# A change to a kernel

A Trainium2 kernel in raw Bass. Each change is traced through the code before it is run; then its result is given, and at the end why.

## The inputs

The reference program's inputs, by name, type and shape:

~~~text
x: float32 [4, 256, 256]
ctx_1024: float32 [4, 4096, 256]
mask_Bx1xSxS2_if1: int32 [4, 1, 256, 4096]
L0_xattn_Wv: float32 [16, 16]
L0_xattn_Wk: float32 [16, 16]
L0_xattn_Wq: float32 [16, 16]
L0_xattn_Wo: float32 [256, 256]
L0_xattn_bo: float32 [256]
L0_attn_Wq: float32 [256, 256]
L0_attn_bq: float32 [256]
L0_attn_Wk: float32 [256, 256]
L0_attn_bk: float32 [256]
L0_attn_Wv: float32 [256, 256]
L0_attn_bv: float32 [256]
L0_attn_Wo: float32 [256, 256]
L0_attn_bo: float32 [256]
L0_ffn_Wg: float32 [256, 8]
L0_ffn_We: float32 [256, 256]
L0_ffn_be: float32 [256]
L1_xattn_w_q: float32 [256, 256]
L1_xattn_w_k: float32 [256, 256]
L1_xattn_w_v: float32 [256, 256]
L1_attn_norm_w: float32 [256]
L1_attn_norm_b: float32 [256]
L1_attn_fwd_in_proj_w: float32 [512, 128]
L1_attn_fwd_conv_w: float32 [256, 1, 4]
L1_attn_fwd_conv_b: float32 [256]
L1_attn_fwd_x_proj_w: float32 [40, 256]
L1_attn_fwd_dt_proj_w: float32 [256, 8]
L1_attn_fwd_dt_proj_b: float32 [256]
L1_attn_fwd_A_log: float32 [256, 16]
L1_attn_fwd_D: float32 [256]
L1_attn_fwd_out_proj_w: float32 [128, 256]
L1_attn_bwd_in_proj_w: float32 [512, 128]
L1_attn_bwd_conv_w: float32 [256, 1, 4]
L1_attn_bwd_conv_b: float32 [256]
L1_attn_bwd_x_proj_w: float32 [40, 256]
L1_attn_bwd_dt_proj_w: float32 [256, 8]
L1_attn_bwd_dt_proj_b: float32 [256]
L1_attn_bwd_A_log: float32 [256, 16]
L1_attn_bwd_D: float32 [256]
L1_attn_bwd_out_proj_w: float32 [128, 256]
L1_ffn_tile_sigs: float32 [8, 256]
L1_ffn_W: float32 [8, 256, 256]
L1_ffn_b: float32 [8, 256]
~~~

## The kernel

This version passes the check below. Parts that the changes do not touch are left out, as marked.

~~~python
from contextlib import ExitStack
import concourse.bass as bass
from concourse import mybir
ALU = mybir.AluOpType
ACT = mybir.ActivationFunctionType
AX = mybir.AxisListType
F32 = mybir.dt.float32
BF16 = mybir.dt.bfloat16
I32 = mybir.dt.int32
U32 = mybir.dt.uint32
P = 128
B, S, E, SK = 4, 256, 256, 4096
H, D = 16, 16
T = S // P
# ... lines 15 to 17 left out
HG = 4
GC = H // HG // C
# ... lines 20 to 25 left out
VP = D + 1
class Chain:
    def __init__(self, eng, sem):
        self.eng, self.sem, self.n = eng, sem, 0
# ... lines 30 to 49 left out
    sb = lambda name, shape, dt=F32: ctx.enter_context(nc.sbuf_tensor(f"{stage}_{name}", shape, dt))
    def sem(name):
        sems.append(nc.alloc_semaphore(f"{stage}_{name}"))
        return sems[-1]
    return ctx, sb, sem
class Norm:
    def __init__(self, sb, sem, banks, turned=True):
# ... lines 57 to 61 left out
        if turned:
            self.xnT = sb("xnT", [P, C, B * S])
            self.xn_turned, self.xnT_ready = sem("xn_turned"), sem("xnT_ready")
    def vector(self, dve, src, k=0):
# ... lines 66 to 73 left out
        for r in range(ROWS):
            dve.tensor_scalar(self.xn[:, r], src[:, r], self.mv[:, r, 0:1], self.rstd[:, r:r + 1], ALU.subtract, ALU.mult).then_inc(self.xn_ready, 1)
# ... lines 76 to 78 left out
    def tensor(self, pe, ident):
        for b in range(B):
# ... lines 81 to 83 left out
            for c in range(C):
                for t in range(T):
                    mm = pe.transpose(self.banks[b % 2][:, c * S + t * P:c * S + (t + 1) * P], self.xn[:, b * T + t, c * P:(c + 1) * P], ident[:])
# ... lines 87 to 92 left out
FIRST_P = -(H + LEAD)
CROSS_PER = 4
GROUPS = H // HG
PAIRS_OF_KT = KT // 2
CROSS_ITS = B * GROUPS * PAIRS_OF_KT
# ... lines 98 to 102 left out
DUE = {
    "ao": [(19, 1), (35, 1), (49, 1), (65, 1)], "out": [(19, 3), (35, 3), (49, 3), (65, 3)],
# ... lines 105 to 131 left out
def attention(nc, a, X, ps, ident, tops):
    ctx, sb, sem = scope(nc, "attn")
    with ctx:
        VW = HG * VP + 32 - VP
        bounds = [0, SK, 2 * SK]
        for width in (KT * HG * D, KT * VW, KT * VW, HG * 2 * S, HG * 2 * S, GROUPS * B * S, MASK_PIECE, MASK_PIECE):
# ... lines 138 to 141 left out
        vstage = region(2).rearrange("p (k j d) -> p k j d", k=KT, d=D)
        values = [region(3 + i).rearrange("p (k v) -> p k v", k=KT) for i in range(2)]
        probs = [region(5 + i).rearrange("p (j s) -> p j s", j=HG) for i in range(2)]
        qpad = region(7).rearrange("p (g s) -> p g s", g=GROUPS)
# ... lines 146 to 152 left out
        accT = sb("accT", [P, GROUPS, S])
        recip = sb("recip", [P, T, H])
        chk = sb("chk", [P, T * H])
# ... lines 156 to 162 left out
        w16 = sb("w16", [D, 2, D])
        m16 = sb("m16", [D, D])
# ... lines 165 to 170 left out
        stats = sb("stats", [P, T, 6])
        mv = sb("mv", [P, T, 2])
        ve = sb("ve", [P, T])
        rstd = sb("rstd", [P, T])
        mhalf = sb("mhalf", [P, T])
        wq = sb("wq", [P, C, GROUPS, HG, 32])
        wk = sb("wk", [P, C, GROUPS, HG, 32])
        wv = sb("wv", [P, C, E])
        wo = sb("wo", [P, C, E])
        bq = sb("bq", [P, GROUPS])
        bk = sb("bk", [P, GROUPS])
        bv = sb("bv", [P, E])
        bo = sb("bo", [P, E])
        xn = sb("xn", [P, T, E])
# ... lines 185 to 191 stand in the diff
        nmax = sb("nmax", [P, T])
# ... lines 193 to 199 stand in the diff
        wg = sb("wg", [P, C, EX])
        we = sb("we", [P, C, E])
        be = sb("be", [P, E])
        expert = sb("expert", [P, EX])
        upto = sb("upto", [P, P])
        xm = sb("xm", [P, T, E])
        xmT = sb("xmT", [P, C, S])
        lg = sb("lg", [P, T, EX])
        best = sb("best", [P, T, 8])
        idx = sb("idx", [P, T, 8], U32)
        idxf = sb("idxf", [P, T])
        oh = sb("oh", [P, ROWS, EX])
        ohsum = sb("ohsum", [P, B, EX])
        lmax = sb("lmax", [P, T])
# ... lines 214 to 235 left out
        gV = sb("gV", [P, HG, D])
        gv = sb("gv", [P, HG * VP + 32 - VP])
# ... lines 238 to 245 left out
        gone_m = sb("gone_m", [P, T, HG])
        x_loaded = [sem(f"x_loaded{b}") for b in range(B)]
        fold_loaded, wo_loaded, zeroed, v_placed = sem("fold_loaded"), sem("wo_loaded"), sem("zeroed"), sem("v_placed")
        m_made, m_copied, m_placed, w2_made, w2_copied = sem("m_made"), sem("m_copied"), sem("m_placed"), sem("w2_made"), sem("w2_copied")
        kx_zeroed = sem("kx_zeroed")
        consts, ident_ready, w_zeroed, w_loaded = sem("consts"), sem("ident_ready"), sem("w_zeroed"), sem("w_loaded")
        var_ready, rstd_ready, xn_ready = sem("var_ready"), sem("rstd_ready"), sem("xn_ready")
        xall_ready, xall_turned, xall_copied = sem("xall_ready"), sem("xall_turned"), sem("xall_copied")
        q_made, q_copied, bo0_added, bo_added = sem("q_made"), sem("q_copied"), sem("bo0_added"), sem("bo_added")
        dve_step, pool_step, passed = sem("dve_step"), sem("pool_step"), sem("passed_pool")
        k_loaded = [sem(f"k_loaded{i}") for i in range(2)]
        v_loaded, values_ready = sem("v_loaded"), sem("values_ready")
        mask_loaded, mask_checked = [sem(f"mask_loaded{i}") for i in range(2)], sem("mask_checked")
        scores_made, exp_done, pv_done, acc_copied = sem("scores_made"), sem("exp_done"), sem("pv_done"), sem("acc_copied")
        misc_made, misc_taken = sem("misc_made"), sem("misc_taken")
# ... lines 261 to 267 stand in the diff
        ck_loaded = [sem(f"ck_loaded{m}") for m in range(4)]
        cv_loaded = [sem(f"cv_loaded{m}") for m in range(4)]
        c_scores, c_copied, c_max, c_nmax, c_exp = sem("c_scores"), sem("c_copied"), sem("c_max"), sem("c_nmax"), sem("c_exp")
        c_turned, c_pT, c_pv, o_ready = sem("c_turned"), sem("c_pT"), sem("c_pv"), sem("o_ready")
        gen = [{n: sem(f"gen_{n}{b}") for n in ("key_loaded", "value_loaded", "top_stored", "top_loaded", "scores", "copied", "taken", "shifted", "exp", "value_placed",
                                                 "pv", "acc", "turned", "turn", "heads", "step")} for b in range(B)]
        slots = ps[:, 0:HG, :]
        acc, S_, T_, M_ = ps[:, 4, 0:S], ps[:, 5, :], ps[:, 6, :], ps[:, 7, :]
        c_bank, c_turn, c_acc = (lambda n: ps[:, n % 2, :]), (lambda n: ps[:, 2 + n % 2, :]), ps[:, 4, 0:E]
        where = lambda p: (p // H, p % H // HG, p % HG)
        PICKS = 4 * (TOPK // 8)
        misc = {}
        block = ctx.enter_context(nc.Block())
        @block.tensor
        def _(pe):
            def begin(*name):
                misc[name] = len(misc)
                pe.wait_ge(misc_taken, misc[name])
            def cross_scores(m):
# ... lines 287 to 289 left out
                for i in range(2):
# ... lines 291 to 294 left out
                    for u in range(2):
                        k0 = (2 * kk + u) * P
                        for j in (2 * i, 2 * i + 1):
                            rows = slice(32 * j, 32 * j + 32)
                            mm = pe.matmul(ps[:, first + j - 2 * i, u * S:(u + 1) * S], kx[n % 2][rows, k0:k0 + P], qpad[rows, n % GROUPS, b * S:(b + 1) * S],
                                           start=True, stop=True)
                    mm.then_inc(scores_made, 1)
            def cross_products(m):
# ... lines 303 to 307 left out
                for u in range(2):
                    for j in range(HG):
                        mm = pe.matmul(acc[32 * j:32 * j + 32], values[n % 2][:, 2 * kk + u, j * VP:j * VP + 32], probs[m % 2][:, j, u * S:(u + 1) * S],
                                       start=(kk == 0 and u == 0), stop=(kk == PAIRS_OF_KT - 1 and u == 1), skip_group_check=True)
                mm.then_inc(pv_done, 1)
            def turn_acc(b, g):
                pe.wait_ge(acc_copied, GROUPS * b + g + 1)
                begin("acc", b, g)
                for t in range(T):
                    mm = pe.transpose(M_[:, t * P:(t + 1) * P], accT[:, g, t * P:(t + 1) * P], ident[:])
                mm.then_inc(misc_made, 1)
            def count_bad(b):
                pe.wait_ge(bad_ready, b + 1)
                begin("bad", b)
                pe.matmul(M_[:, 0:1], ones[:], bad[:], start=True, stop=True).then_inc(misc_made, 1)
            def general_batch(b, m):
                s_ = gen[b]
                pe.wait_ge(exp_done, 2 * m + 2)
                pe.wait_ge(misc_taken, len(misc))
                def scores(g, it):
                    pe.wait_ge(s_["key_loaded"], (it + 1) * 80)
                    pe.wait_ge(s_["copied"], it)
                    for j in range(HG):
                        rows = slice(32 * j, 32 * j + D)
                        mm = pe.matmul(slots[:, j, 0:S], gK[rows, :], qpad[rows, g, b * S:(b + 1) * S], start=True, stop=True)
                    mm.then_inc(s_["scores"], 1)
                def products(g, k, first, last):
# ... lines 335 to 337 left out
                    for j in range(HG):
                        mm = pe.matmul(M_[32 * j:32 * j + 32, 0:S], gv[:, j * VP:j * VP + 32], gs[:, j, :], start=first, stop=last, skip_group_check=True)
                    mm.then_inc(s_["pv"], 1)
                for g in range(GROUPS):
# ... lines 342 to 356 left out
                    for t in range(T):
                        mm = pe.transpose(M_[:, t * P:(t + 1) * P], gacc[:, t * P:(t + 1) * P], ident[:])
                    mm.then_inc(s_["turned"], 1)
                pe.wait_ge(s_["turn"], GROUPS)
                pe.wait_ge(s_["heads"], GROUPS)
            def turn_heads(b, m):
                pe.wait_ge(misc_taken, misc["bad", b] + 1)
# ... lines 364 to 366 left out
                begin("heads", b)
                for c in range(C):
                    for t in range(T):
                        mm = pe.transpose(M_[:, c * S + t * P:c * S + (t + 1) * P], heads[:, t, c * P:(c + 1) * P], ident[:])
                mm.then_inc(misc_made, 1)
            def project(b):
                begin("projected", b)
                for t in range(T):
                    for c in range(C):
                        mm = pe.matmul(M_[:, t * E:(t + 1) * E], headsT[:, c, t * P:(t + 1) * P], W2[:, c, :], start=(c == 0), stop=(c == C - 1))
                mm.then_inc(misc_made, 1)
            def turn_x(b):
                pe.wait_ge(xn_ready, b + 1)
                begin("xn", b)
                for c in range(C):
                    for t in range(T):
                        mm = pe.transpose(M_[:, c * S + t * P:c * S + (t + 1) * P], xn[:, t, c * P:(c + 1) * P], ident[:])
                mm.then_inc(misc_made, 1)
            def make_qk(b, g):
                begin("qk", b, g)
                for i, w in enumerate((wq, wk)):
                    for c in range(C):
                        mm = pe.matmul(M_[:, i * S:(i + 1) * S], w[:, c, g].rearrange("p j d -> p (j d)"), xnT[:, c, :], start=(c == 0), stop=(c == C - 1))
                mm.then_inc(misc_made, 1)
            def make_v(b):
                begin("v", b)
                for t in range(T):
                    for c in range(C):
                        mm = pe.matmul(M_[:, t * E:(t + 1) * E], xnT[:, c, t * P:(t + 1) * P], wv[:, c, :], start=(c == 0), stop=(c == C - 1))
                mm.then_inc(misc_made, 1)
            def scores(p):
                b, g, j = where(p)
                rows = slice(32 * j, 32 * j + 32)
                if j == 0:
                    pe.wait_ge(misc_taken, misc["qk", b, g] + 1)
                pe.wait_ge(s_copied, p)
                for t in range(T):
                    mm = pe.matmul(S_[:, t * S:(t + 1) * S], qT[rows, g, t * P:(t + 1) * P], kT[rows, g, :], start=True, stop=True)
                mm.then_inc(s_made, 1)
            def turn_pm(p):
                pe.wait_ge(pm_ready, p + 1)
                pe.wait_ge(pT_ready, p)
                for t in range(T):
                    for k in range(T):
                        mm = pe.transpose(T_[:, (t * T + k) * P:(t * T + k + 1) * P], pm[:, t, k * P:(k + 1) * P], ident[:])
                mm.then_inc(pm_turned, 1)
            def products(p):
                b, g, j = where(p)
                pe.wait_ge(pT_ready, p + 1)
# ... lines 416 to 427 stand in the diff
                        mm = pe.transpose(M_[:, c * S + t * P:c * S + (t + 1) * P], ao[:, t, c * P:(c + 1) * P], ident[:])
                mm.then_inc(misc_made, 1)
            def project_ao(b):
                begin("out", b)
                for t in range(T):
                    for c in range(C):
                        mm = pe.matmul(M_[:, t * E:(t + 1) * E], aoT[:, c, t * P:(t + 1) * P], wo[:, c, :], start=(c == 0), stop=(c == C - 1))
                mm.then_inc(misc_made, 1)
            def turn_rows(name, b, src):
                begin(name, b)
                for c in range(C):
                    for t in range(T):
                        mm = pe.transpose(M_[:, c * S + t * P:c * S + (t + 1) * P], src[:, t, c * P:(c + 1) * P], ident[:])
                mm.then_inc(misc_made, 1)
            def make_logits(b):
                pe.wait_ge(misc_taken, misc["xm", b] + 1)
                begin("logits", b)
                for t in range(T):
                    for c in range(C):
                        mm = pe.matmul(M_[:, t * EX:(t + 1) * EX], xmT[:, c, t * P:(t + 1) * P], wg[:, c, :], start=(c == 0), stop=(c == C - 1))
                mm.then_inc(misc_made, 1)
            def make_h(b):
                begin("h", b)
                for t in range(T):
                    for c in range(C):
                        mm = pe.matmul(M_[:, t * E:(t + 1) * E], xmT[:, c, t * P:(t + 1) * P], we[:, c, :], start=(c == 0), stop=(c == C - 1))
                mm.then_inc(misc_made, 1)
            def make_places(b):
# ... lines 456 to 458 left out
                begin("place", b)
                for t in range(T):
                    part = M_[:, t * EX:(t + 1) * EX]
# ... lines 462 to 466 left out
                mm.then_inc(misc_made, 1)
            def make_q(b):
                pe.wait_ge(misc_taken, misc["xc", b] + 1)
                begin("q", b)
                for j in range(C):
                    for c in range(C):
                        mm = pe.matmul(M_[:, j * S:(j + 1) * S], G[:, c, j * P:(j + 1) * P], xcT[:, c, :], start=(c == 0), stop=(c == C - 1))
                mm.then_inc(misc_made, 1)
            def project_o(b):
                begin("octx", b)
                for t in range(T):
                    for c in range(C):
                        mm = pe.matmul(M_[:, t * E:(t + 1) * E], oT[:, c, t * P:(t + 1) * P], wv2[:, c, :], start=(c == 0), stop=(c == C - 1))
                mm.then_inc(misc_made, 1)
            def ctx_scores(b, t, m):
                n = (b * T + t) * CTX_CHUNKS + m
                if t == 0 and m == 0:
                    pe.wait_ge(misc_taken, misc["q", b] + 1)
# ... lines 485 to 491 left out
            def ctx_turn(b, t, w):
# ... lines 493 to 496 left out
                for i in range(4):
                    k = 4 * w + i
                    mm = pe.transpose(c_turn(n)[:, i * P:(i + 1) * P], sc[:, t, k * P:(k + 1) * P], ident[:])
# ... lines 500 to 511 left out
            pe.matmul(ps[0:D, 6, 0:D], w16[:, 0, :], w16[:, 1, :], start=True, stop=True).then_inc(m_made, 1)
            pe.wait_ge(ident_ready, 1)
            for b in range(B):
# ... lines 515 to 517 left out
                for c in range(C):
                    for t in range(T):
                        mm = pe.transpose(ps[:, b % 2, c * S + t * P:c * S + (t + 1) * P], xn_all[:, b * T + t, c * P:(c + 1) * P], ident[:])
                mm.then_inc(xall_turned, 1)
            pe.wait_ge(m_placed, 16 * 8)
            for w in range(2):
                pe.wait_ge(xall_copied, 2 * w + 2)
                for g in range(GROUPS):
                    i = w * GROUPS + g
# ... lines 527 to 546 left out
            for p in range(FIRST_P, LAST_P):
                done = p - 1
                for slot in range(CROSS_PER):
                    m = cross_it(p, slot)
                    if m is not None:
                        cross_scores(m)
                        if m:
                            cross_products(m - 1)
                    elif cross_it(p, slot - 1) == CROSS_ITS - 1 or (slot == 0 and cross_it(p - 1, CROSS_PER - 1) == CROSS_ITS - 1):
                        cross_products(CROSS_ITS - 1)
                    unit = ctx_unit(p, slot)
                    if unit is not None and unit[1] < T:
                        ctx_scores(*unit)
                    elif unit is not None:
                        ctx_turn(unit[0], unit[1] - T, unit[2])
                    before = ctx_unit(p, slot - 1) if slot else ctx_unit(p - 1, CROSS_PER - 1)
                    if before is not None and before[1] >= T:
                        ctx_products(before[0], before[1] - T, before[2])
                    h, d = (p + LEAD) // H, (p + LEAD) % H
                    ending = 0 <= h < B and p + LEAD >= 0
# ... lines 567 to 572 stand in the diff
                        if 0 <= p + 1 < B * H and (p + 1) % H:
                            scores(p + 1)
                        if ending and d == 0:
                            turn_acc(h, GROUPS - 1)
                        if ending and d == 2:
                            turn_x(h)
                    if slot == 2:
                        if 0 <= done < B * H:
                            products(done)
                        if ending and d == 2:
                            make_qk(h, 0)
                    if slot == 3:
                        n = (p - FIRST_P) // CROSS_PER - 1
                        if (p - FIRST_P) % CROSS_PER == 0 and 0 <= n < B * GROUPS and n % GROUPS < GROUPS - 1:
                            turn_acc(n // GROUPS, n % GROUPS)
# ... lines 588 to 593 left out
                        if 0 <= p < B * H:
                            b, q = p // H, p % H
# ... lines 596 to 599 left out
                    for b in due("ao", p, slot):
# ... lines 601 to 623 left out
        def _(sp):
            x = a["x"].rearrange("b (t p) d -> b p t d", p=P)
            def load_group(n):
                b, g = n // GROUPS, n % GROUPS
# ... lines 628 to 631 left out
                for j in range(HG):
                    r = g % 2 * 64 + j * D
                    sp.dma_start(kx[n % 2][32 * j:32 * j + D, :], a["ctxT"][b * C + g // 2, r:r + D, :]).then_inc(k_loaded[n % 2], 16)
# ... lines 635 to 653 left out
            for gc in range(2):
                for j in range(HG):
                    r = 64 * gc + D * j
                    sp.dma_start(Mpad[r:r + D, gc, 32 * j:32 * j + D], m16[:]).then_inc(m_placed, 16)
            for h in range(P // D):
                sp.dma_start(Vbd[h * D:(h + 1) * D, h * D:(h + 1) * D], a["wv0"]).then_inc(v_placed, 16)
            sp.wait_ge(w_zeroed, 4)
            for w, name in ((wq, "wq1T"), (wk, "wk1T")):
                for c in range(C):
                    sp.dma_start(w[:, c, :, :, 0:D].rearrange("p g j d -> p (g j) d"),
                                 a[name][c * P:(c + 1) * P, :].rearrange("p (h d) -> p h d", d=D)).then_inc(w_loaded, 16)
# ... lines 665 to 668 left out
            for w, name in ((bq, "bq1"), (bk, "bk1")):
                for j in range(HG):
                    sp.dma_start(w[32 * j:32 * j + D, :], a[name][j]).then_inc(w_loaded, 16)
# ... lines 672 to 678 left out
            for n in range(B * GROUPS):
                if n + 1 < B * GROUPS:
# ... lines 681 to 698 left out
        def _(pool):
# ... lines 700 to 703 left out
            def place_values(n):
# ... lines 705 to 707 left out
                pool.tensor_copy(values[n % 2][:, :, 0:HG * VP].rearrange("p k (j v) -> p k j v", v=VP)[:, :, :, 0:D], vstage).then_inc(values_ready, 1)
            def find_bad(b):
# ... lines 710 to 715 left out
                step(pool.tensor_tensor(mfold[:, 6:7], mfold[:, 5:6], least[:], ALU.mult))
                pool.tensor_scalar(bad[:], mfold[:, 6:7], -1.0, 1.0, ALU.mult, ALU.add).then_inc(bad_ready, 1)
            def general_batch(b):
                s_ = gen[b]
                keep4 = gkeep[:].unsqueeze(1).to_broadcast([P, HG, S])
                neg4 = gneg[:].unsqueeze(1).to_broadcast([P, HG, S])
                flat = lambda tile: tile[:].rearrange("p j q -> p (j q)")
                def load_keys(g, k, it):
                    pool.wait_ge(s_["copied"], it)
                    k0 = bass.ds(k * P, P)
                    for j in range(HG):
                        r = g % 2 * 64 + j * D
                        pool.dma_start(gK[32 * j:32 * j + D, :], a["ctxT"][b * C + g // 2, r:r + D, k0]).then_inc(s_["key_loaded"], 16)
# ... lines 729 to 731 left out
                def masked(it, steps):
                    n = it * 8 + steps
                    pool.tensor_scalar(gneg[:], gm[:], 0.0, None, ALU.is_equal).then_inc(s_["step"], 1)
                    pool.wait_ge(s_["step"], n + 1)
                    pool.sem_inc(passed, 1)
                    pool.tensor_scalar(gkeep[:], gneg[:], -1.0, 1.0, ALU.mult, ALU.add).then_inc(s_["step"], 1)
                    pool.wait_ge(s_["step"], n + 2)
                    pool.sem_inc(passed, 1)
                    pool.tensor_scalar(gneg[:], gneg[:], NEG, None, ALU.mult).then_inc(s_["step"], 1)
                    pool.wait_ge(s_["step"], n + 3)
                    pool.wait_ge(s_["copied"], it + 1)
                    pool.tensor_tensor(gs[:], gs[:], keep4, ALU.mult).then_inc(s_["step"], 1)
                    pool.wait_ge(s_["step"], n + 4)
                    pool.tensor_tensor(gs[:], gs[:], neg4, ALU.add).then_inc(s_["step"], 1)
                    pool.wait_ge(s_["step"], n + 5)
                    pool.sem_inc(passed, 1)
                for g in range(GROUPS):
# ... lines 749 to 757 left out
                        pool.sem_inc(s_["step"], 2)
# ... lines 759 to 768 left out
                    def shifted(k, it, nth):
                        load_keys(g, k, it)
                        pool.wait_ge(s_["pv"], nth)
                        pool.dma_start(gV[:].rearrange("p j d -> p (j d)"), a["ctxV"][b * GROUPS + g].rearrange("p (k n) -> p k n", k=KT)[:, bass.ds(k, 1), :]
# ... lines 773 to 775 left out
                        pool.tensor_copy(gv[:, 0:HG * VP].rearrange("p (j v) -> p j v", v=VP)[:, :, 0:D], gV[:]).then_inc(s_["value_placed"], 1)
                        masked(it, extra + 1)
                        pool.tensor_tensor(gs[:], gs[:], gM[:], ALU.subtract).then_inc(s_["shifted"], 1)
                        pool.sem_inc(s_["step"], 3)
# ... lines 780 to 785 left out
                    pool.tensor_tensor(gone[:], gturn[:, :, :, D], gone_m[:], ALU.pow).then_inc(s_["step"], 1)
                    pool.wait_ge(s_["step"], n + 1)
                    pool.sem_inc(passed, 1)
                    pool.tensor_tensor(heads[:, :, g * HG * D:(g + 1) * HG * D].rearrange("p t (j d) -> p t j d", d=D), gturn[:, :, :, 0:D],
                                       gone[:].unsqueeze(3).to_broadcast([P, T, HG, D]), ALU.mult).then_inc(s_["heads"], 1)
                    pool.sem_inc(s_["step"], 3)
                    pool.wait_ge(s_["step"], n + 4)
            def keep_top(p):
# ... lines 794 to 800 left out
                pool.tensor_tensor(pm[:], pm[:], e[:, i], ALU.mult).then_inc(pm_ready, 1)
            pool.memset(kx[0], 0.0).then_inc(kx_zeroed, 1)
            pool.memset(ident[:], 0.0).then_inc(pool_step, 1)
            pool.wait_ge(pool_step, 1)
            pool.affine_select(out=ident[:], in_=ident[:], compare_op=ALU.not_equal, fill=1.0, base=0,
# ... lines 806 to 833 left out
            pool.tensor_tensor(X[:], X[:], bo0[:].unsqueeze(1).to_broadcast([P, ROWS, E]), ALU.add).then_inc(bo0_added, 1)
            roots = [B]
            for p in range(FIRST_P, LAST_P):
                h, d = (p + LEAD) // H, (p + LEAD) % H
                ending = 0 <= h < B and p + LEAD >= 0
                if 0 <= p - 1 < B * H:
# ... lines 840 to 842 left out
                if ending and d == 1:
                    pool.wait_ge(misc_taken, misc["bad", h] + 1)
# ... lines 845 to 848 left out
                if (p - FIRST_P) % CROSS_PER == 1 and n < B * GROUPS:
                    place_values(n)
                if ending and d == 2:
# ... lines 852 to 854 left out
                    pool.tensor_tensor(X[:, h * T:(h + 1) * T], X[:, h * T:(h + 1) * T], bo[:].unsqueeze(1).to_broadcast([P, T, E]), ALU.add).then_inc(bo_added, 1)
# ... lines 856 to 870 left out
        def _(act):
# ... lines 872 to 878 left out
            def copy_acc(n):
                b, g = n // GROUPS, n % GROUPS
                act.wait_ge(pv_done, PAIRS_OF_KT * (n + 1))
                if b:
                    act.wait_ge(misc_made, misc["acc", b - 1, g] + 1)
# ... lines 884 to 887 left out
            def take_misc(out, part, *name):
                act.wait_ge(misc_made, misc[name] + 1)
                act.copy(out, part).then_inc(misc_taken, 1)
            def take_qk(b, g):
                act.wait_ge(misc_made, misc["qk", b, g] + 1)
                act.activation(qT[:, g, :], M_[:, 0:S], ACT.Identity, bias=bq[:, g:g + 1])
                act.activation(kT[:, g, :], M_[:, S:2 * S], ACT.Identity, bias=bk[:, g:g + 1]).then_inc(misc_taken, 1)
# ... lines 895 to 897 left out
                    act.wait_ge(picked, PICKS * (p - 2) + 4)
                act.copy(s[:, p % 2].rearrange("p t k -> p (t k)"), S_).then_inc(s_copied, 1)
            def soft(p):
                i = p % 2
                act.wait_ge(picked, PICKS * p + 2)
                act.mul(nmax[:], top[:, :, 0, 0], -0.25).then_inc(nmax_ready, 1)
                act.wait_ge(nmax_ready, p + 1)
                if p >= 2:
                    act.wait_ge(pm_ready, p - 1)
                for t in range(T):
                    act.activation(e[:, i, t], s[:, i, t], ACT.Exp, scale=0.25, bias=nmax[:, t:t + 1]).then_inc(e_ready, 1)
                act.wait_ge(e_ready, T * (p + 1))
            def take_pT(p):
                act.wait_ge(pm_turned, p + 1)
                if p:
# ... lines 913 to 922 stand in the diff
                    act.wait_ge(s_["scores"], it + 1)
                    act.copy(gs[:], slots[:, :, 0:S]).then_inc(s_["copied"], 1)
                def exp(nth):
                    act.wait_ge(s_["shifted"], nth + 1)
                    act.activation(gs[:], gs[:], ACT.Exp, scale=1.0 / 16.0).then_inc(s_["exp"], 1)
                for g in range(GROUPS):
                    first = 2 * g * KT
                    if g == 0:
                        copy(0)
                    with act.Fori(0 if g else 1, KT) as k:
                        act.wait_ge(s_["taken"], k + g * KT)
                        copy(k + first)
                    act.wait_ge(s_["taken"], (g + 1) * KT)
                    if g == 0:
                        copy(KT)
# ... lines 938 to 943 left out
                    act.copy(gacc[:], M_[:, 0:S]).then_inc(s_["acc"], 1)
                    act.wait_ge(s_["turned"], g + 1)
                    if g:
                        act.wait_ge(s_["heads"], g)
                    act.copy(gturn[:].rearrange("p t j v -> p (t j v)"), M_[:, 0:S]).then_inc(s_["turn"], 1)
# ... lines 949 to 973 left out
            for w in range(2):
                for g in range(GROUPS):
                    act.wait_ge(q_made, w * GROUPS + g + 1)
# ... lines 977 to 979 left out
            for p in range(FIRST_P, LAST_P):
                done = p - 1
                h, d = (p + LEAD) // H, (p + LEAD) % H
                ending = 0 <= h < B and p + LEAD >= 0
                for slot in range(CROSS_PER):
# ... lines 985 to 1000 left out
                    elif cross_it(p, slot - 1) == CROSS_ITS - 1 or (slot == 0 and cross_it(p - 1, CROSS_PER - 1) == CROSS_ITS - 1):
                        copy_acc(B * GROUPS - 1)
                    if slot == 0:
                        if 0 <= p < B * H:
                            soft(p)
                        b, q = p // H, p % H
                        if 0 <= p < B * H and q in (3, 7, 11):
                            take_qk(b, (q + 1) // 4)
                        if ending and d == 1:
                            act.wait_ge(misc_taken, misc["bad", h] + 1)
# ... lines 1011 to 1013 left out
                    if slot == 1:
                        if 0 <= done < B * H:
                            take_pT(done)
                        if ending and d == 1:
                            take_misc(headsT[:].rearrange("p c s -> p (c s)"), M_, "heads", h)
                        if ending and d == 2:
                            take_misc(xnT[:].rearrange("p c s -> p (c s)"), M_, "xn", h)
                    if slot == 2:
                        if 0 <= p + 1 < B * H and (p + 1) % H:
# ... lines 1023 to 1026 left out
                    if slot == 3:
                        if ending and d == 0:
                            take_sums(done) if done >= 0 else None
                            take_misc(general[:, h:h + 1], M_[:, 0:1], "bad", h)
                        elif ending and d == 2:
                            take_scores(p + 1)
                        elif 0 <= done < B * H:
                            take_sums(done)
                    taken = (lambda name: due_after(name, p)) if slot == 0 else (lambda name: due(name, p, slot - 1))
                    if slot in (0, 2):
                        for b in taken("ao"):
                            take_misc(flat_c(aoT), M_, "ao", b)
                        for b in taken("xm"):
                            take_misc(flat_c(xmT), M_, "xm", b)
                        for b in taken("xc"):
                            take_misc(flat_c(xcT), M_, "xc", b)
                        for b in taken("q"):
                            take_misc(q2[:, b % 2].rearrange("p c s -> p (c s)"), M_, "q", b)
                        for b in taken("o"):
                            take_misc(flat_c(oT), M_, "o", b)
# ... lines 1047 to 1050 left out
        def _(dve):
            count = [0]
            def step(ins):
                count[0] += 1
                ins.then_inc(dve_step, 1)
                dve.wait_ge(dve_step, count[0])
            def normalise(k, x, out):
# ... lines 1058 to 1062 left out
                step(dve.tensor_scalar(out[:, 0], x[:, 0], mv[:, 0, 0:1], rstd[:, 0:1], ALU.subtract, ALU.mult))
                return dve.tensor_scalar(out[:, 1], x[:, 1], mv[:, 1, 0:1], rstd[:, 1:2], ALU.subtract, ALU.mult)
            def divide(b, g):
                dve.wait_ge(misc_made, misc["acc", b, g] + 1)
                turned = M_[:, 0:S].rearrange("p (t j v) -> p t j v", t=T, j=HG)
                step(dve.reciprocal(recip[:, :, g * HG:(g + 1) * HG], turned[:, :, :, D]))
                dve.tensor_tensor(heads[:, :, g * HG * D:(g + 1) * HG * D].rearrange("p t (j d) -> p t j d", d=D), turned[:, :, :, 0:D],
                                  recip[:, :, g * HG:(g + 1) * HG].unsqueeze(3).to_broadcast([P, T, HG, D]), ALU.mult).then_inc(misc_taken, 1)
            def check(b):
                r = recip[:].rearrange("p t h -> p (t h)")
                step(dve.tensor_scalar(chk[:], r, SMALLEST, None, ALU.is_ge))
                step(dve.scalar_tensor_tensor(out=chk[:], in0=r, scalar=LARGEST, in1=chk[:], op0=ALU.is_le, op1=ALU.mult))
                dve.tensor_reduce(least[:], chk[:], AX.X, ALU.min).then_inc(checked, 1)
            def add(b, name):
                x = X[:, b * T:(b + 1) * T].rearrange("p t e -> p (t e)")
                dve.wait_ge(misc_made, misc[name, b] + 1)
                dve.tensor_tensor(x, x, M_, ALU.add).then_inc(misc_taken, 1)
# ... lines 1080 to 1093 stand in the diff
                dve.wait_ge(misc_taken, misc["logits", b] + 1)
                for t in range(T):
                    step(dve.max(best[:, t], lg[:, t]))
                for t in range(T):
                    step(dve.max_index(idx[:, t], best[:, t], lg[:, t]))
                step(dve.tensor_copy(idxf[:], idx[:, :, 0]))
                step(dve.tensor_scalar(oh[:, T * b], expert[:], idxf[:, 0:1], None, ALU.is_equal))
                dve.tensor_scalar(oh[:, T * b + 1], expert[:], idxf[:, 1:2], None, ALU.is_equal).then_inc(oh_ready, 1)
                dve.tensor_scalar(lmax[:], best[:, :, 0], -1.0, None, ALU.mult).then_inc(lmax_ready, 1)
            def add_bias(b):
                dve.wait_ge(misc_made, misc["h", b] + 1)
                dve.tensor_tensor(hb[:], M_.rearrange("p (t e) -> p t e", t=T), be[:].unsqueeze(1).to_broadcast([P, T, E]), ALU.add).then_inc(misc_taken, 1)
            def add_expert(b):
                dve.wait_ge(den_ready, T * (b + 1))
                step(dve.reciprocal(gate[:], den[:]))
                dve.wait_ge(misc_made, misc["place", b] + 1)
                dve.tensor_tensor(place[:], M_[:, 0:T * EX].rearrange("p (t e) -> p t e", t=T), oh[:, T * b:T * (b + 1)], ALU.mult).then_inc(misc_taken, 1)
                dve.wait_ge(misc_taken, misc["place", b] + 1)
                step(dve.reduce_sum(rank[:], place[:], AX.X))
                step(dve.tensor_scalar(keep[:], rank[:], float(CAP), None, ALU.is_le))
                step(dve.tensor_tensor(keep[:], keep[:], gate[:], ALU.mult))
                for t in range(T):
                    x = X[:, T * b + t]
                    step(dve.scalar_tensor_tensor(out=x, in0=hb[:, t], scalar=keep[:, t:t + 1], in1=x, op0=ALU.mult, op1=ALU.add))
            def ctx_max(b, t, m):
# ... lines 1119 to 1121 left out
                if m == CTX_CHUNKS // 2 - 1:
                    dve.wait_ge(c_max, (b * T + t + 1) * (CTX_CHUNKS // 2))
                    step(dve.reduce_max(cmax[:, t:t + 1], mx[:, t], AX.X))
                    dve.tensor_scalar(cmax[:, t:t + 1], cmax[:, t:t + 1], -1.0 / 16.0, None, ALU.mult).then_inc(c_nmax, 1)
            def ctx_divide(b, t):
                dve.wait_ge(c_exp, (b * T + t + 1) * (CTX_CHUNKS // 2))
                step(dve.reduce_sum(crecip[:, t:t + 1], cden[:, t], AX.X))
                step(dve.reciprocal(crecip[:, t:t + 1], crecip[:, t:t + 1]))
                dve.wait_ge(c_pv, (b * T + t + 1) * CTX_CHUNKS)
                dve.tensor_scalar(o[:, t], c_acc, crecip[:, t:t + 1], None, ALU.mult).then_inc(o_ready, 1)
            def between(p, turn):
                h, d = (p + LEAD) // H, (p + LEAD) % H
                ending = 0 <= h < B and p + LEAD >= 0
                if turn == 1:
                    n = (p - 1 - FIRST_P) // CROSS_PER - 1
                    if (p - 1 - FIRST_P) % CROSS_PER == 0 and 0 <= n < B * GROUPS and n % GROUPS < GROUPS - 1:
# ... lines 1138 to 1145 stand in the diff
                        normalise(norms[0], X[:, b * T:(b + 1) * T], xm).then_inc(xm_ready, 1)
                        norms[0] += 1
                    for b in due_after("logits", p):
                        choose(b)
                    for b in due_after("h", p):
                        add_bias(b)
                    for b in due_after("place", p):
                        add_expert(b)
                        normalise(norms[0], X[:, b * T:(b + 1) * T], xc).then_inc(xc_ready, 1)
# ... lines 1155 to 1160 stand in the diff
                        ctx_max(unit[0], unit[1], unit[2] // 2)
                for b in range(B):
                    if (turn == 1 and p == CTX_P[b] + 6) or (turn == 3 and p == CTX_P[b] + 8):
                        ctx_divide(b, 0 if turn == 1 else 1)
                if turn == 5 and ending and d == 0:
                    divide(h, GROUPS - 1)
                    dve.wait_ge(misc_taken, misc["acc", h, GROUPS - 1] + 1)
                    check(h)
                if turn == 0 and ending and d == 2:
                    if h == 0:
                        dve.wait_ge(bo0_added, 1)
                    add(h, "projected")
                    normalise(norms[0], X[:, h * T:(h + 1) * T], xn).then_inc(xn_ready, 1)
                    norms[0] += 1
            def select(p):
# ... lines 1176 to 1195 left out
            dve.tensor_copy(m16[:], ps[0:D, 6, 0:D]).then_inc(m_copied, 1)
# ... lines 1197 to 1202 left out
            for p in range(FIRST_P, LAST_P):
                if 0 <= p < B * H:
# ... lines 1205 to 1225 left out
def state_space(nc, a, X, ps, ident):
    ctx, sb, sem = scope(nc, "ssm")
    with ctx:
        norm = Norm(sb, sem, [ps[:, 0, :], ps[:, 1, :]], turned=False)
# ... lines 1230 to 1271 left out
        spreadk = lambda i: flat(two(i)).unsqueeze(1).to_broadcast([P, C, TIME])
# ... lines 1273 to 1287 left out
        def _(pool):
# ... lines 1289 to 1297 left out
            for d in range(2):
                pool.wait_ge(du_ready, C * d + C)
                def inputs(n, last):
                    for j in range(2):
# ... lines 1302 to 1304 left out
                        pool.tensor_tensor(bu[j][:], brow[j][:].unsqueeze(1).to_broadcast([P, C, TIME]), du[:], ALU.mult).then_inc(bu_done, 1)
# ... lines 1306 to 1353 left out
        def _(pe):
            pe.sem_inc(summed, 2)
            pe.wait_ge(mirror_ready, 1)
            for b in range(B):
# ... lines 1358 to 1361 left out
                for t in range(T):
                    pe.transpose(bank[:, t * P:(t + 1) * P], norm.xn[:, b * T + t, 0:P], ident[:])
# ... lines 1364 to 1367 left out
            for d in range(2):
# ... lines 1369 to 1404 left out
                def add_state(N, j, last=False):
                    pe.wait_ge(hc_ready, N + 2)
                    for k in range(C):
                        for w in range(HALVES):
                            mm = pe.matmul(two(k)[:, w, :], ident[:], hc[j][:, k, w * 512:(w + 1) * 512], start=False,
# ... lines 1410 to 1433 left out
        def _(dve):
# ... lines 1435 to 1445 left out
            for r in range(ROWS):
                dve.tensor_tensor(norm.xn[:, r], norm.xn[:, r], nw[:], ALU.mult).then_inc(ln_scaled, 1)
# ... lines 1448 to 1450 left out
            for i in range(3):
                step(dve.tensor_copy(sel[32 * i:32 * i + 32], ident[32 * i:32 * i + 32, 32 * i:32 * i + 32].unsqueeze(2).to_broadcast([32, 32, P])))
            dve.sem_inc(sel_ready, 1)
            dve.wait_ge(a_exp, 1)
            step(dve.tensor_scalar(A[:], A[:], -1.0, None, ALU.mult))
            dve.sem_inc(a_ready, 1)
            for d in range(2):
                step.restart()
                for k in range(C):
                    step(dve.tensor_scalar(diag[:, k], ident[:], dcol[:, d, k:k + 1], None, ALU.mult))
                dve.sem_inc(diag_ready, 1)
                dve.wait_ge(xc_copied, C * d + C)
                for k in range(C):
                    out = cv[:, k].rearrange("p (b s) -> p b s", b=B)
                    tap = lambda i: xcp[:, k, :, i:i + S]
                    step(dve.tensor_scalar(out, tap(TAPS - 1), cw[:, d, k, TAPS - 1:TAPS], cb[:, d, k:k + 1], ALU.mult, ALU.add))
                    for i in range(TAPS - 1):
                        step(dve.scalar_tensor_tensor(out=out, in0=tap(i), scalar=cw[:, d, k, i:i + 1], in1=out, op0=ALU.mult, op1=ALU.add))
# ... lines 1469 to 1478 left out
                for k in range(C):
# ... lines 1480 to 1482 left out
                    step(dve.tensor_tensor(du[:, k], dt[:, k], xc[:, k], ALU.mult))
                    dve.sem_inc(du_ready, 1)
                def scans(n, last):
                    for j in range(2):
# ... lines 1487 to 1491 left out
                        for k in range(C):
                            dve.tensor_tensor_scan(h[:, k], decay[j][:, k], bu[j][:, k], 0.0, ALU.mult, ALU.add).then_inc(h_done, 1)
# ... lines 1494 to 1497 left out
                        dve.tensor_tensor(hc[j][:], spreadk(3), h[:], ALU.mult).then_inc(hc_ready, 1)
# ... lines 1499 to 1501 left out
                for k in range(C):
                    for b in range(B):
                        cols = slice(b * S, (b + 1) * S)
                        out = cv[:, k, cols]
                        step(dve.tensor_tensor(out if d == 0 else out[:, ::-1], flat(two(k))[:, cols], sz[:, k, cols], ALU.mult))
# ... lines 1507 to 1511 left out
def routed(nc, a, X, ps, ident, out):
    ctx, sb, sem = scope(nc, "ffn")
    with ctx:
# ... lines 1515 to 1561 left out
        def _(pe):
            norm.tensor(pe, ident)
# ... lines 1564 to 1570 left out
            for r in range(ROWS):
# ... lines 1572 to 1578 left out
                if r == 0:
                    pe.wait_ge(oh_ready, 1)
                    for i in range(ROWS // PER):
                        for s in range(PER):
                            mm = pe.transpose(ohp(i)[:, s * P:(s + 1) * P], oh[:, i * PER + s], ident[:])
# ... lines 1584 to 1590 left out
        def _(dve):
# ... lines 1592 to 1602 left out
            for r in range(ROWS):
# ... lines 1604 to 1606 left out
                for x in range(EX):
                    if x % 2 == 0:
                        dve.wait_ge(y_made, r * PAIRS + x // 2 + 1)
                    ins = dve.scalar_tensor_tensor(out=X[:, r] if x == EX - 1 else y[:], in0=pairs(x // 2)[:, x % 2], scalar=oh[:, r, x:x + 1], in1=y[:],
                                                   op0=ALU.mult, op1=ALU.add)
# ... lines 1612 to 1618 left out
def program(nc, a, out, tops):
    with ExitStack() as ctx:
        X = ctx.enter_context(nc.sbuf_tensor("X", [P, ROWS, E], F32))
        ident = ctx.enter_context(nc.sbuf_tensor("ident", [P, P], F32))
        ps = ctx.enter_context(nc.psum_tensor("ps", [P, 8, 512], F32))
        attention(nc, a, X, ps, ident, tops)
        state_space(nc, a, X, ps, ident)
        routed(nc, a, X, ps, ident, out)
# ... lines 1627 to 1629 left out
def layouts(i):
# ... lines 1631 to 1633 left out
    return {
# ... lines 1635 to 1637 left out
        "ctxV": c(ctx.reshape(B, KT, P, H // HG, HG * D).transpose(0, 3, 2, 1, 4).reshape(B * H // HG, P, KT * HG * D)),
# ... lines 1639 to 1642 left out
        "bq1": c(np.asarray(i["L0_attn_bq"]).reshape(H // HG, HG, D).transpose(1, 2, 0)),
        "bk1": c(np.asarray(i["L0_attn_bk"]).reshape(H // HG, HG, D).transpose(1, 2, 0)),
# ... lines 1645 to 1653 left out
        "dcol": c(np.stack([w.reshape(C, P).T for w in both(i, "D")], 1)),
# ... lines 1655 to 1670 left out
~~~

## The check

Each version is built for the chip and then run in the instruction-level simulator with its race detector on. The run must end, and the outputs must be finite and agree with the reference within bounds. A version can fail by a data race, a semaphore race, a deadlock, NaN or inf, wrong values, a read of memory that it has not written, or a refusal by the build. The simulator fills memory that was never written with NaN and refuses most reads of bytes that still belong to an earlier tile.

## Change 1, to the kernel above

~~~diff
--- before.py
+++ after.py
@@ -185,7 +185,8 @@
         xnT = sb("xnT", [P, C, S])
         qT = sb("qT", [P, GROUPS, S])
         kT = sb("kT", [P, GROUPS, S])
-        v = sb("v", [P, 2 * T, H, VP])
+        v = sb("v", [P, 2 * T, H * VP + 32 - VP])
+        vh = v[:, :, 0:H * VP].rearrange("p k (h d) -> p k h d", d=VP)
         s = sb("s", [P, 2, T, S])
         top = sb("top", [P, T, TOPK // 8, 8])
         work = sb("work", [P, 2, T, S])
@@ -193,7 +194,7 @@
         e = sb("e", [P, 2, T, S])
         pm = sb("pm", [P, T, S])
         pT = sb("pT", [P, T, T, P])
-        sums = sb("sums", [P, T, HG, VP])
+        accS = sb("accS", [P, S])
         srecip = sb("srecip", [P, T, HG])
         ao = sb("ao", [P, T, E])
         aoT = sb("aoT", [P, C, S])
@@ -261,7 +262,6 @@
         heads_ready, checked, bad_ready = sem("heads_ready"), sem("checked"), sem("bad_ready")
         s_made, s_copied, picked, nmax_ready, e_ready = sem("s_made"), sem("s_copied"), sem("picked"), sem("nmax_ready"), sem("e_ready")
         sel_ready, pm_ready, pm_turned, pT_ready = sem("sel_ready"), sem("pm_ready"), sem("pm_turned"), sem("pT_ready")
-        ao_ready = sem("ao_ready")
         moe_loaded, moe_consts, lmax_ready, den_ready = sem("moe_loaded"), sem("moe_consts"), sem("lmax_ready"), sem("den_ready")
         oh_ready, ohsum_ready, xm_ready, xc_ready = sem("oh_ready"), sem("ohsum_ready"), sem("xm_ready"), sem("xc_ready")
         ctx_w_loaded, g_made, g_copied = sem("ctx_w_loaded"), sem("g_made"), sem("g_copied")
@@ -416,12 +416,18 @@
                 begin("sums", p)
                 if p % H == 0:
                     pe.wait_ge(misc_taken, misc["v", b] + 1)
-                for t in range(T):
-                    for k in range(T):
-                        mm = pe.matmul(M_[:, t * VP:(t + 1) * VP], pT[:, t, k, :], v[:, b % 2 * T + k, g * HG + j, :], start=(k == 0), stop=(k == T - 1))
+                head = (g * HG + j) * VP
+                for k in range(T):
+                    mm = pe.matmul(M_[32 * j:32 * j + 32, 0:S], v[:, b % 2 * T + k, head:head + 32], pT[:, :, k, :], start=(k == 0), stop=(k == T - 1))
+                mm.then_inc(misc_made, 1)
+            def turn_sums(b, g):
+                pe.wait_ge(misc_taken, misc["sums", (b * GROUPS + g + 1) * HG - 1] + 1)
+                begin("self", b, g)
+                for t in range(T):
+                    mm = pe.transpose(M_[:, t * P:(t + 1) * P], accS[:, t * P:(t + 1) * P], ident[:])
                 mm.then_inc(misc_made, 1)
             def turn_ao(b):
-                pe.wait_ge(ao_ready, GROUPS * (b + 1))
+                pe.wait_ge(misc_taken, misc["self", b, GROUPS - 1] + 1)
                 begin("ao", b)
                 for c in range(C):
                     for t in range(T):
@@ -567,6 +573,8 @@
                     if slot == 0:
                         if 0 <= done < B * H:
                             turn_pm(done)
+                        if 0 <= p - 2 < B * H and (p - 2) % HG == HG - 1:
+                            turn_sums(*where(p - 2)[0:2])
                         if ending and d == 1:
                             turn_heads(h, m if m is not None else CROSS_ITS - 1)
                     if slot == 1:
@@ -913,10 +921,8 @@
                     act.wait_ge(misc_made, misc["sums", p - 1] + 1)
                 act.copy(pT[:].rearrange("p t k q -> p (t k q)"), T_).then_inc(pT_ready, 1)
             def take_sums(p):
-                b, g, j = where(p)
-                if j == 0 and p:
-                    act.wait_ge(ao_ready, GROUPS * b + g)
-                take_misc(sums[:, :, j, :], M_[:, 0:T * VP].rearrange("p (t v) -> p t v", t=T), "sums", p)
+                rows = slice(32 * where(p)[2], 32 * where(p)[2] + 32)
+                take_misc(accS[rows, :], M_[rows, 0:S], "sums", p)
             def general_batch(b):
                 s_ = gen[b]
                 def copy(it):
@@ -1080,14 +1086,15 @@
                 dve.wait_ge(misc_taken, misc[name, b] + 1)
             def add_v(b):
                 dve.wait_ge(misc_made, misc["v", b] + 1)
-                dve.tensor_tensor(v[:, b % 2 * T:(b % 2 + 1) * T, :, 0:D], M_.rearrange("p (t h d) -> p t h d", t=T, d=D),
+                dve.tensor_tensor(vh[:, b % 2 * T:(b % 2 + 1) * T, :, 0:D], M_.rearrange("p (t h d) -> p t h d", t=T, d=D),
                                   bv[:].rearrange("p (h d) -> p h d", d=D).unsqueeze(1).to_broadcast([P, T, H, D]), ALU.add).then_inc(misc_taken, 1)
             def divide_self(p):
                 b, g, j = where(p)
-                dve.wait_ge(misc_taken, misc["sums", p] + 1)
-                step(dve.reciprocal(srecip[:], sums[:, :, :, D]))
-                dve.tensor_tensor(ao[:, :, g * HG * D:(g + 1) * HG * D].rearrange("p t (j d) -> p t j d", d=D), sums[:, :, :, 0:D],
-                                  srecip[:].unsqueeze(3).to_broadcast([P, T, HG, D]), ALU.mult).then_inc(ao_ready, 1)
+                dve.wait_ge(misc_made, misc["self", b, g] + 1)
+                turned = M_[:, 0:S].rearrange("p (t j v) -> p t j v", t=T, j=HG)
+                step(dve.reciprocal(srecip[:], turned[:, :, :, D]))
+                dve.tensor_tensor(ao[:, :, g * HG * D:(g + 1) * HG * D].rearrange("p t (j d) -> p t j d", d=D), turned[:, :, :, 0:D],
+                                  srecip[:].unsqueeze(3).to_broadcast([P, T, HG, D]), ALU.mult).then_inc(misc_taken, 1)
             def choose(b):
                 dve.wait_ge(misc_made, misc["logits", b] + 1)
                 dve.tensor_copy(lg[:].rearrange("p t e -> p (t e)"), M_[:, 0:T * EX]).then_inc(misc_taken, 1)
@@ -1138,8 +1145,6 @@
                         divide(n // GROUPS, n % GROUPS)
                     if p - 1 >= 0 and (p - 1) // H < B and (p - 1) % H == 0:
                         add_v((p - 1) // H)
-                    if 0 <= p - 2 < B * H and (p - 2) % HG == HG - 1:
-                        divide_self(p - 2)
                     for b in due_after("out", p):
                         dve.wait_ge(bo_added, b + 1)
                         add(b, "out")
@@ -1155,6 +1160,8 @@
                         norms[0] += 1
                     for b in due_after("octx", p):
                         add(b, "octx")
+                    if 0 <= p - 2 < B * H and (p - 2) % HG == HG - 1:
+                        divide_self(p - 2)
                 if turn in (3, 6):
                     unit = ctx_unit(p - 1, 1 if turn == 3 else 3)
                     if unit is not None and unit[1] < T:
~~~

### Trace

1. The hunks, in order.
- `v` goes from [P, 4, 16, 17] to [P, 4, 287]. The view `vh` covers its first 272 columns.
- `sums` is replaced by `accS` [P, 256].
- The semaphore `ao_ready` is removed.
- PE `products` now writes `M_[32j:32j+32, 0:256]` (bank 7) with V stationary. `turn_sums` is new, under the misc name "self", and `turn_ao` waits on `misc_taken`.
- The PE loop calls `turn_sums` at slot 0.
- ACT `take_sums` copies one 32-row quadrant.
- DVE `add_v` writes through `vh`. `divide_self` reads `M_` and increments `misc_taken`.
- In `between`, `divide_self` moves to the end of turn 1.

2. Shapes of the new product. `head = (g * HG + j) * VP` runs from 0 (g=0, j=0) through 119 (head 7) to 255 (head 15). The slice 255:287 ends exactly at the tile's 16*17+15 = 287 columns. The moving operand `pT[:, :, k, :]` is [128, 2, 128], which is 256 columns in t, q order. The output is therefore [32, 256] fp32, 1 KiB of one bank. The contraction runs over the 128 keys of chunk k, and both chunks accumulate. The sum matches the old one, transposed.

3. Does `start` on one head damage another? The Trainium skill's PSUM page limits the clear to the bank times the 32-partition quadrants written. Each head uses its own quadrant, and its k=0, k=1 pair ends before the next head starts. Each quadrant is also copied out before the next `begin`, so nothing live shares the bank.

4. What fills the columns read beyond a head? For head 0, columns 17:32 are head 1's values, written by `add_v`, which fills all 16 heads. For head 15, columns 272:287 are padding, and `add_v` does not reach them. Column 16 of each head must also hold ones. The initialisation of `v` is in left-out lines that the diff does not touch. A four-index slice there would no longer fit a 3-D tile, while a whole-tile fill would fit both shapes; the printed lines do not decide this. Row 17 and above of each quadrant land in columns 17:32 of `turned`, which `divide_self` never reads.

5. The turn. `accS` has its four row blocks 0, 32, 64 and 96 written by `take_misc(accS[rows, :], M_[rows, 0:S], ...)`, so all 128 rows exist before `turn_sums`. Its wait is `misc["sums", (b * GROUPS + g + 1) * HG - 1] + 1`: key 3 for (0,0), 31 for (1,3), 63 for (3,3). Each was begun on PE at iteration p-1, slot 2, so the key exists at p, slot 0. The transposes give q on partitions and (j, v) on columns, which is what `"p (t j v) -> p t j v"` splits: 2*4*32 = 256.

6. Can the next group overwrite `accS` too early? The wait on `ao_ready` in `take_sums` is gone. The next "sums" on PE runs `begin`, which waits until every earlier misc, "self" included, is taken. DVE took "self" only after `misc_made` for it. ACT then waits `misc_made` for the new sums. The chain PE transposes, DVE, PE, ACT closes the reuse.

7. `ao` and `srecip`. The write of `ao` increments `misc_taken`, and `turn_ao` waits for `misc["self", b, GROUPS - 1] + 1`. The last groups are issued at p = 17, 33, 49 and 65, slot 0; `DUE["ao"]` is (19,1), (35,1), (49,1), (65,1), so each key precedes its use, at 49 and 65 by one slot. The next batch writes `ao` first at p = 21, 37 and 53, after `misc_made` of a later PE misc, hence after the turn of `ao`. `srecip` is rewritten only after the earlier multiply's increment let the next "self" begin.

8. Does DVE take misc in the order PE makes it? At p=17 PE has made "v" for batch 1 during iteration 16, where `make_v` is called in a left-out line, and then "self" at slot 0 of 17. DVE's turn 1 runs `add_v` and the `due_after` blocks before `divide_self`. "out" is due at (19,3), (35,3), (49,3), (65,3), so it is added at 20, 36, 50 and 66, iterations without a "self". `divide` falls where (p+18)%4 == 0, that is p%4 == 2, while "self" needs p%4 == 1. The move to the end puts older results first, so `misc_taken` stays a single sequence.

9. Could the new DVE wait close a cycle? At turn 1 DVE now waits for PE slot 0 of the same p. PE must pass `turn_pm(p-1)`, which needs pool's `pm` for p-1, made from selections of DVE's previous iteration and `soft(p-1)`. It also needs `take_pT(p-2)`, in ACT's iteration p-1, slot 1. The cross and context work of slot 0 needs ACT, whose slot 0 includes `soft(p)` with `picked >= PICKS * p + 2`. If turn 1 came before those two picks, a loop might form; `select` is left out. `ctx_divide(b, 0)` already waits at turn 1 of CTX_P+6 for `c_pv`. With four units per p, and `before` products taken one slot later, that count appears to complete at PE slot 0 of that same p. That dependence shape then already exists, which weighs against a cycle here.

10. `turn_heads` in the same slot is at d==1. Since `take_scores(p + 1)` at d==2 precedes p = 16h, LEAD is 3, and "self" occurs at d = 0, 4, 8 or 12. The two never share an iteration. PE at (49,1) waits for DVE turn 1, which waits for "v" and "self", both already issued.

11. Operand rules. In `divide_self` the multiply has one PSUM tensor input and one SBUF input, in line with the skill's limit of one PSUM tensor input for VectorE. ACT copies start at matching quadrants, and the matmul's output starts at 0, 32, 64 or 96. Space grows by 240 + 480 = 720 bytes per partition; the total cannot be formed.

12. Weighing. No printed line yields a fault. The riskiest new access is ACT's overwrite of `accS` after its turn, closed by `pe.wait_ge(misc_taken, misc[name])` in `begin`. What remains open is the unseen fill of `v`'s padding and the position of turn 1 inside `select`. The forecast is that the version passes.

Verdict before the run: it passes the check (chance of passing: 82 in 100).

### Result

The version passed the check. It also gave the right result on a Trainium2 chip.

## Why change 1 passed

A near version deadlocked:

~~~text
DeadlockException: Deadlock detected!
simulate(): machine quiescent with 54 timeline(s) still parked — deadlock:
  core 0 I-10764: parked on SemWait { wait: SyncWait { sync_type: semaphore, id: 149, ant_name: Some("attn_picked"), wait_mode: sem_ge_imm, wait_value: Some(832), wait_reg: None }, receive_overhead_ns: 8 }
  core 0 I-14434: parked on SemWait { wait: SyncWait { sync_type: semaphore, id: 138, ant_name: Some("attn_scores_made"), wait_mode: sem_ge_imm, wait_value: Some(355), wait_reg: None }, receive_overhead_ns: 8 }
[cut]
~~~

From that version to this one:

~~~diff
--- before.py
+++ after.py
@@ -1146,6 +1146,4 @@
                     if p - 1 >= 0 and (p - 1) // H < B and (p - 1) % H == 0:
                         add_v((p - 1) // H)
-                    if 0 <= p - 2 < B * H and (p - 2) % HG == HG - 1:
-                        divide_self(p - 2)
                     for b in due_after("out", p):
                         dve.wait_ge(bo_added, b + 1)
@@ -1163,4 +1161,6 @@
                     for b in due_after("octx", p):
                         add(b, "octx")
+                    if 0 <= p - 2 < B * H and (p - 2) % HG == HG - 1:
+                        divide_self(p - 2)
                 if turn in (3, 6):
                     unit = ctx_unit(p - 1, 1 if turn == 3 else 3)
~~~

The riskiest point is the order in which DVE empties bank 7. `turn_sums` calls `begin("self", b, g)`, whose `pe.wait_ge(misc_taken, misc[name])` holds PE until every earlier result is taken. `divide_self` now waits on `misc_made` for that "self". So DVE must take anything PE made earlier before it waits there. The moved call, placed after the `due_after` blocks, does this.

The near version called `divide_self(p - 2)` before `due_after("out", p)`. If an older result was still for DVE to take, DVE waited for "self" while PE waited for DVE. "out" itself is taken at 20, 36, 50 and 66, never with a "self". The culprit is therefore likely "logits", "h", "place" or "octx", whose due times are left out.

The message names no pair, but its numbers fit a stop at p = 25, where 25 % 4 = 1. Cross iterations add 2 to `scores_made` each. If they run four per p from -19, slot 0 of p = 25 ends at 354, and the parked wait asks for 355, the first half of iteration 177, which PE issues only after `turn_sums`. `attn_picked` 832 would be the end of head 25's selection if PICKS is 32, a value not printed.

The deciding rule comes from the code: `begin` holds PE until every earlier result is taken.

The trace in hindsight. Step 8 decided it: "The move to the end puts older results first" is the near version's fault, seen from the safe side. It checked only "v", "out" and `divide` with numbers; "logits", "h", "place" and "octx" have left-out due times and were covered by the ordering alone.

Step 8 has one false clause: `divide` does not fall only where p%4 == 2. The call `divide(h, GROUPS - 1)` at turn 5 with d == 0 runs at p = -3, 13, 29 and 45, and the last three also have a "self". It does no harm, because PE makes that result at slot 1, after "self", and DVE takes it at turn 5, after `divide_self` at turn 1. The other counts hold. Recounted: 255 + 32 = 287, keys 3, 31 and 63, LEAD 3, and 240 + 480 = 720 bytes.

Step 4 left the fill of `v` open and step 9 left open turn 1's place inside `select` and the `c_pv` count; both rest on left-out lines. The pass settles both doubts for the simulator, and the right chip result agrees. Step 12 called the overwrite of `accS` the riskiest access; the near run shows the drain order was the nearer danger.

To carry over. When a consumer starts to wait on a result whose producer first waits for all earlier results of a shared bank to be taken, check that the consumer's engine takes every older result before that wait, on every iteration where both fall due.
